# A change to a kernel

A Trainium2 kernel in raw Bass. Each change is traced through the code before it is run; then its result is given, and at the end why.

## The inputs

From the reference program:

~~~python
kernel_name = 'mk_adj_resnorm_d1_adj_256_c81e37'
~~~

The reference program's inputs, by name, type and shape:

~~~text
x: float32 [8192, 256]
adj: int32 [8192, 8192]
L0_gnn_W: float32 [256, 256]
L0_gnn_a_src: float32 [256, 1]
L0_gnn_a_dst: float32 [256, 1]
L0_gnn_W_bcdt: float32 [256, 384]
L0_gnn_b_bcdt: float32 [384]
L0_gnn_abp_w: float32 [128, 256]
L0_gnn_abp_b: float32 [256]
L0_gnn_cp_w: float32 [128, 1]
L0_gnn_cp_b: float32 [1]
L0_gnn_W_hz: float32 [256, 1024]
L0_gnn_b_hz: float32 [1024]
L0_gnn_out_w: float32 [512, 256]
L0_gnn_out_b: float32 [256]
L0_gnn_fe1_w: float32 [256, 512]
L0_gnn_fe1_b: float32 [512]
L0_gnn_fe_ln_g: float32 [512]
L0_gnn_fe_ln_b: float32 [512]
L0_gnn_fe2_w: float32 [512, 256]
L0_gnn_fe2_b: float32 [256]
L0_gnn_A: float32 [128]
L0_gnn_D: float32 [1]
L0_gnn_g1_w: float32 [512, 512]
L0_gnn_g1_b: float32 [512]
L0_gnn_g_ln_g: float32 [512]
L0_gnn_g_ln_b: float32 [512]
L0_gnn_g2_w: float32 [512, 256]
L0_gnn_g2_b: float32 [256]
L0_gnn_ln_g: float32 [256]
L0_gnn_ln_b: float32 [256]
~~~

## The kernel

This version passes the check below. Parts that the changes do not touch are left out, as marked.

~~~python
from contextlib import ExitStack
import concourse.bass as bass
from concourse import mybir
F32 = mybir.dt.float32
F32R = mybir.dt.float32r
BF16 = mybir.dt.bfloat16
I32 = mybir.dt.int32
ALU = mybir.AluOpType
ACT = mybir.ActivationFunctionType
AX = mybir.AxisListType
RED = bass.bass_isa.ReduceOp
P = 128
# ... lines 13 to 15 left out
STRIPS = 4
# ... lines 17 to 19 left out
    N, F = x.shape
    TILES = N // P
    GROUPS = N // ROWS
    FK = F // P
# ... lines 24 to 34 left out
            ident=sb("ident", [P, P]), identb=sb("identb", [P, P], BF16),
# ... lines 36 to 48 left out
def project(nc, dims, x, w, keep, wh_rows, r_row, dsh_row):
    F, TILES, FK, FE = dims["F"], dims["TILES"], dims["FK"], dims["FE"]
    SLOTS = 2
    ident, identb, s_all, d_all = keep["ident"], keep["identb"], keep["s"], keep["d"]
    q_all, f_all, ext, flag, whsum = keep["q"], keep["f"], keep["ext"], keep["flag"], keep["whsum"]
    with ExitStack() as ctx:
# ... lines 55 to 64 left out
        wh = sb("wh", [P, SLOTS, FE])
# ... lines 66 to 69 left out
        bias = sb("bias", [P, 2])
# ... lines 71 to 75 left out
        ps_w = ctx.enter_context(nc.psum_tensor("ps_w", [P, SLOTS, 512], F32))
# ... lines 77 to 106 left out
                def store(i, k):
                    sp.wait_ge(wh_ready, i * SLOTS + k + 1 + SLOTS)
                    sp.dma_start(wh_rows[bass.ds((i * SLOTS + k) * P, P), :], wh[:, k, :]).then_inc(wh_stored[k], 16)
# ... lines 110 to 219 left out
def attend(nc, dims, adj, keep, wh_rows, att_rows, r_row, dsh_row):
    F, TILES, GROUPS, FE, NCH = (dims[k] for k in ("F", "TILES", "GROUPS", "FE", "NCH"))
# ... lines 222 to 226 left out
    identb, ident = keep["identb"], keep["ident"]
    q_all, f_all, flag = keep["q"], keep["f"], keep["flag"]
    with ExitStack() as ctx:
        def sb(name, shape, dt=F32):
            return ctx.enter_context(nc.sbuf_tensor(name, shape, dt))
# ... lines 232 to 244 left out
        acc = ctx.enter_context(nc.psum_tensor("acc", [P, STRIPS, 512], F32))
        turned = ctx.enter_context(nc.psum_tensor("turned", [P, CHUNK, 1024], BF16))
# ... lines 247 to 265 left out
        with nc.Block() as block:
# ... lines 267 to 309 left out
            def _(pe):
                def turn(n, m, k):
                    if k == 0:
                        pe.wait_ge(mask_ready, n + 1)
                    pe.wait_ge(q_made, n * CHUNK + k + 1)
                    for s in range(STRIPS):
                        last = nc.tensor.transpose(turned[:, k, s * P:(s + 1) * P], mask[:, m, s, k * P:(k + 1) * P], identb[:, :])
                    last.then_inc(turn_done, 1)
                def products(n, c, g, k, first=False, final=False):
# ... lines 319 to 330 left out
                    for s in range(STRIPS):
                        cols = slice(s * P, (s + 1) * P)
                        last = nc.tensor.matmul(acc[:, s, 0:FE], q_lo[:, k, cols], g_hi[:, bass.ds(j, 1), :].rearrange("p a f -> p (a f)"),
# ... lines 334 to 385 left out
            def _(act):
# ... lines 387 to 400 left out
                def body(base, g_out=None):
                    for k in range(BODY):
                        high_part(base + k, k)
                        if g_out is not None and k == 3:
                            evacuate(g_out)
# ... lines 406 to 422 left out
def split_parts(nc, dims, keep, wh_rows, g_hi, g_lo, adj_sb):
    TILES, FE = dims["TILES"], dims["FE"]
    f_all = keep["f"]
    SLOTS, PER = 2, 4
    with ExitStack() as ctx:
# ... lines 428 to 438 left out
        with nc.Block() as block:
# ... lines 440 to 448 left out
            def _(act):
                with act.Fori(0, STEPS) as i:
                    for k in range(SLOTS):
                        act.wait_ge(rows_in[k], i * 16 + 16)
                        for t in range(PER):
                            tile = i * (SLOTS * PER) + (k * PER + t)
                            nc.scalar.activation(g_hi[:, bass.ds(tile, 1), :].rearrange("p a f -> p (a f)"), slot(k)[:, t, :], ACT.Copy,
                                                 scale=f_all[:, bass.ds(tile, 1)]).then_inc(hi_made, 1)
# ... lines 457 to 468 left out
def slow_path(nc, dims, adj, keep, wh_rows, att_rows, dsh_row, sem, sb, buf, acc, turned):
    F, TILES, FE = dims["F"], dims["TILES"], dims["FE"]
    W = CHUNK * P
    C = dims["N"] // W
    ident, s_all, ext = keep["ident"], keep["s"], keep["ext"]
# ... lines 474 to 479 left out
    mx = sb("sl_mx", [P, C])
    row = sb("sl_row", [P, 6])
    in1, in2, stored = sem("sl_in1"), sem("sl_in2"), sem("sl_stored")
# ... lines 483 to 486 left out
    turn, wt_done, prod = sem("sl_turn"), sem("sl_wt_done"), sem("sl_prod")
# ... lines 488 to 517 left out
    def tensor(pe):
        with pe.Fori(0, TILES) as t:
            with pe.Fori(0, C) as c:
                n = t * C + c
                pe.wait_ge(pick2, n + 1)
                for k in range(CHUNK):
                    last = nc.tensor.transpose(ps_t[:, k * P:(k + 1) * P], picked[:, k * P:(k + 1) * P], ident[:, :])
                last.then_inc(turn, 1)
                pe.wait_ge(wt_done, n + 1)
                for k in range(CHUNK):
                    last = nc.tensor.matmul(acc[:, 0, 0:FE], wt[:, k * P:(k + 1) * P], whc[:, k, :],
# ... lines 529 to 535 left out
    def vector(dve):
# ... lines 537 to 539 left out
        with dve.Fori(0, TILES) as t:
            with dve.Fori(0, C) as c:
                dve.wait_ge(in1, (t * C + c) * 32 + 32)
                neighbours(dsh, pick1, t * C + c + 1)
                nc.vector.tensor_reduce(mx[:, bass.ds(c, 1)], picked, AX.X, ALU.max).then_inc(max_done, 1)
            def step(i, ins):
                ins.then_inc(row_step, 1)
                dve.wait_ge(row_step, t * 6 + (i + 7))
# ... lines 548 to 555 left out
            dve.wait_ge(stored, t * 16 + 16)
            nc.vector.memset(total, 0.0).then_inc(zeroed, 1)
            with dve.Fori(0, C) as c:
                n = t * C + c
                dve.wait_ge(in2, n * 48 + 48)
                nc.vector.tensor_scalar(z, dsh, row[:, 0:1], row[:, 3:4], ALU.add, ALU.min).then_inc(z_done, 1)
                dve.wait_ge(z_done, n + 1)
                nc.vector.scalar_tensor_tensor(out=lz, in0=z, scalar=SLOPE, in1=z, op0=ALU.mult, op1=ALU.max).then_inc(lz_done, 1)
                dve.wait_ge(ex_done, n + 1)
                neighbours(ex, pick2, n + 1)
                dve.wait_ge(turn, n + 1)
# ... lines 567 to 570 left out
                nc.vector.tensor_tensor(total, total, acc[:, 0, 0:FE], ALU.add).then_inc(add_done, 1)
    return dict(sync=sync, pool=pool, tensor=tensor, scalar=scalar, vector=vector)
def fuse(nc, dims, x, w, keep, wh_rows, att_rows, out):
    F, TILES, GROUPS, FE, FK, N = (dims[k] for k in ("F", "TILES", "GROUPS", "FE", "FK", "N"))
    S = w["abp_w"].shape[0]
    DI = w["fe1_w"].shape[1]
    G1 = w["g1_w"].shape[1]
    ident, whsum = keep["ident"], keep["whsum"]
# ... lines 579 to 588 left out
    with ExitStack() as ctx:
        def sb(name, shape, dt=F32):
            return ctx.enter_context(nc.sbuf_tensor(name, shape, dt))
# ... lines 592 to 595 left out
        vec = {n: sb(n + "_bc", [P, w[n].shape[0]]) for n in spread}
        cpw = sb("cpw_bc", [P, S])
        cpb1 = sb("cpb1", [P, 1])
        d2 = sb("d2", [P, 1])
        half = sb("minus_half", [P, 1])
        prepare(nc, w, mats, bias_of, bias_at, NB, LO_ROW, hi, lo, brow, ones, vec, cpw, cpb1, d2, half)
        def rows(name, width, dt=F32):
            return sb(name, [P, STRIPS, width], dt)
        wh, xr, num = rows("wh_in", FE), rows("x_in", F), rows("att_in", FE)
        wht_hi, wht_lo = rows("wht_hi", F, F32R), rows("wht_lo", F, F32R)
        vt_hi, vt_lo = rows("vt_hi", DI, F32R), rows("vt_lo", DI, F32R)
        abt_hi, abt_lo = rows("abt_hi", S, F32R), rows("abt_lo", S, F32R)
        v, th = rows("v", DI), rows("th", DI)
        ab, e = rows("ab", S), rows("e", S)
        hs0 = rows("hs0", F)
        ha, hs, he, fused = rows("ha", F), rows("hs", F), rows("he", F), rows("fused", F)
        tg = rows("tg", F)
        cj = rows("cj", S)
        st = {n: rows("st_" + n, 6) for n in ("fe", "g", "f", "o")}
        mv = {n: rows("mv_" + n, 2) for n in ("fe", "g", "f", "o")}
        ve = {n: rows("ve_" + n, 3) for n in ("fe", "g", "f", "o")}
        sc = rows("sc", 8)
        ps = ctx.enter_context(nc.psum_tensor("ps", [P, 8, 512], F32))
        steps = ["in_wh", "in_x", "in_att",
# ... lines 620 to 623 left out
                 "t_g", "hi_g", "lo_g", "g2", "tg", "dl", "hh", "m", "f", "f_st", "f_mv", "f_ve", "f_rs", "f_nm", "f_xh", "f_g", "f_n", "y",
                 "o_st", "o_mv", "o_ve", "o_rs", "o_nm", "o_out", "settled", "stored"]
        dma_steps = ("in_wh", "in_x", "in_att", "stored")
        sems = {n: ctx.enter_context(nc.semaphore("fu_" + n)) for n in steps if n not in dma_steps}
        for n in dma_steps:
            for s in range(STRIPS):
                sems[n, s] = ctx.enter_context(nc.semaphore(f"fu_{n}{s}"))
        class Strip:
            def __init__(self, eng, g, s):
                self.eng, self.g, self.s = eng, g, s
            def need(self, *names):
                for n in names:
                    if n in dma_steps:
                        self.eng.wait_ge(sems[n, self.s], self.g * 16 + 32)
                    else:
                        self.eng.wait_ge(sems[n], self.g * STRIPS + (self.s + 1 + STRIPS))
            def free(self, *names):
                for n in names:
                    if n in dma_steps:
                        self.eng.wait_ge(sems[n, self.s], self.g * 16 + 16)
                    else:
                        self.eng.wait_ge(sems[n], self.g * STRIPS + (self.s + 1))
            def settle(self):
                self.eng.sem_inc(sems["settled"], 1)
            def done(self, name, ins):
                if name in dma_steps:
                    ins.then_inc(sems[name, self.s], 16)
                else:
                    ins.then_inc(sems[name], 1)
        with nc.Block() as block:
            @block.sync
            def _(sp):
                for n in steps:
                    if n in dma_steps:
                        for s in range(STRIPS):
                            sp.sem_inc(sems[n, s], 16)
                    else:
                        sp.sem_inc(sems[n], STRIPS)
        xg = x.rearrange("(g s p) f -> g s p f", s=STRIPS, p=P)
        whg = wh_rows.rearrange("(g s p) f -> g s p f", s=STRIPS, p=P)
        attg = att_rows.rearrange("(g s p) f -> g s p f", s=STRIPS, p=P)
        outg = out.rearrange("(g s p) f -> g s p f", s=STRIPS, p=P)
        with nc.Block() as block:
            @block.sync
            def _(sp):
                with sp.Fori(0, GROUPS) as g:
                    for s in range(STRIPS):
                        k = Strip(sp, g, s)
                        k.free("hs0", "t_wh")
                        k.done("in_wh", sp.dma_start(wh[:, s, :], whg[bass.ds(g, 1), s].rearrange("g p f -> (g p) f")))
                    for s in range(STRIPS):
                        k = Strip(sp, g, s)
                        k.free("hn", "wr")
                        k.done("in_att", sp.dma_start(num[:, s, :], attg[bass.ds(g, 1), s].rearrange("g p f -> (g p) f")))
                    for s in range(STRIPS):
# ... lines 679 to 698 stand in the diff
                        nc.tensor.matmul(o, a_hi, hi[mat][:, i, c0:c1], start=False, stop=False)
# ... lines 700 to 819 stand in the diff
            def _(pool):
                def inverse_std(k, n):
                    k.need(n + "_mv")
                    k.settle()
                    k.done(n + "_ve", nc.gpsimd.tensor_scalar(ve[n][:, k.s, 0:1], mv[n][:, k.s, 1:2], EPS, None, ALU.add))
                    k.need(n + "_ve")
                    k.done(n + "_rs", nc.gpsimd.tensor_tensor(ve[n][:, k.s, 1:2], ve[n][:, k.s, 0:1], half[:, :], ALU.pow))
                    k.need(n + "_rs")
# ... lines 828 to 954 stand in the diff
    with ExitStack() as ctx:
        def sb(name, shape, dt=F32):
            return ctx.enter_context(nc.sbuf_tensor(name, shape, dt))
        def sem(name):
            return ctx.enter_context(nc.semaphore(name))
        raw = sb("raw", [P, SLOTS, WIDE])
        braw = sb("braw", [LO_ROW + 1, NB])
        bhi = sb("bhi", [LO_ROW + 1, NB], F32R)
        small = sb("small", [P, 2])
        araw = sb("araw", [LO_ROW + 1, cpw.shape[1]])
        raw_in = [sem(f"wp_raw_in{k}") for k in range(SLOTS)]
        vec_in = sem("wp_vec_in")
        bias_in = sem("wp_bias_in")
        cleared = sem("wp_cleared")
        hi_made = sem("wp_hi_made")
        lo_made = sem("wp_lo_made")
        bias_hi = sem("wp_bias_hi")
        summed = sem("wp_summed")
        done = sem("wp_done")
        S = cpw.shape[1]
        DT = bias_at["W_bcdt"] + 2 * S
        n_vec = len(vec) + 3
        n_bias = 2 * len(mats) + 2
        with nc.Block() as block:
            @block.sync
            def _(sp):
                for i, (n, (m, k, c)) in enumerate(mats.items()):
                    if i >= SLOTS:
                        sp.wait_ge(lo_made, i - SLOTS + 1)
                    sp.dma_start(raw[:, i % SLOTS, 0:k * c].rearrange("p (k c) -> p k c", k=k),
                                 m.rearrange("(k p) c -> p k c", p=P)).then_inc(raw_in[i % SLOTS], 16)
            @block.scalar
            def _(act):
# ... lines 988 to 994 left out
                for n, t in vec.items():
                    act.dma_start(t[:, :], w[n].partition_broadcast(P)).then_inc(vec_in, 16)
                act.dma_start(cpw[:, :], w["cp_w"].rearrange("s o -> (s o)").partition_broadcast(P)).then_inc(vec_in, 16)
                act.dma_start(small[:, 0:1], w["cp_b"].partition_broadcast(P)).then_inc(vec_in, 16)
                act.dma_start(small[:, 1:2], w["D"].partition_broadcast(P)).then_inc(vec_in, 16)
                for i, (n, (m, k, c)) in enumerate(mats.items()):
                    act.wait_ge(raw_in[i % SLOTS], 16 * (i // SLOTS + 1))
                    nc.scalar.copy(hi[n][:, :, :].rearrange("p k c -> p (k c)"), raw[:, i % SLOTS, 0:k * c]).then_inc(hi_made, 1)
                act.wait_ge(summed, 2)
                act.wait_ge(cleared, 1)
                nc.scalar.copy(brow[0:1, :], braw[0:1, :]).then_inc(bias_hi, 1)
                nc.scalar.copy(bhi[LO_ROW:LO_ROW + 1, :], braw[LO_ROW:LO_ROW + 1, :]).then_inc(bias_hi, 1)
# ... lines 1007 to 1011 left out
            def _(dve):
                nc.vector.memset(ones[:, :].bitcast(F32), 1.0).then_inc(done, 1)
                for i, (n, (m, k, c)) in enumerate(mats.items()):
                    dve.wait_ge(hi_made, i + 1)
                    nc.vector.tensor_tensor(lo[n][:, :, :].rearrange("p k c -> p (k c)"), raw[:, i % SLOTS, 0:k * c],
                                            hi[n][:, :, :].rearrange("p k c -> p (k c)").bitcast(F32), ALU.subtract).then_inc(lo_made, 1)
                dve.wait_ge(bias_in, 16 * n_bias)
                for r in (0, LO_ROW):
                    nc.vector.tensor_tensor(braw[r:r + 1, DT:DT + S], braw[r:r + 1, DT:DT + S], araw[r:r + 1, :], ALU.add).then_inc(summed, 1)
                dve.wait_ge(vec_in, 16 * n_vec)
                nc.vector.tensor_scalar(cpb1[:, :], small[:, 0:1], 1.0, None, ALU.add).then_inc(done, 1)
                nc.vector.tensor_scalar(d2[:, :], small[:, 1:2], 2.0, None, ALU.mult).then_inc(done, 1)
                dve.wait_ge(bias_hi, 2)
                nc.vector.tensor_tensor(brow[LO_ROW:LO_ROW + 1, :], braw[LO_ROW:LO_ROW + 1, :], bhi[LO_ROW:LO_ROW + 1, :].bitcast(F32),
                                        ALU.subtract).then_inc(done, 1)
# ... lines 1027 to 1044 left out
~~~

## The check

Each version is built for the chip and then run in the instruction-level simulator with its race detector on. The run must end, and the outputs must be finite and agree with the reference within bounds. A version can fail by a data race, a semaphore race, a deadlock, NaN or inf, wrong values, a read of memory that it has not written, or a refusal by the build. The simulator fills memory that was never written with NaN and refuses most reads of bytes that still belong to an earlier tile. The race detector takes semaphore waits and drains, with what follows from them, as order. Queue order serves between TensorE's matmuls and transposes, except in the row-tile case below; on another engine it does not order a compute instruction's write after an earlier compute instruction's read, whatever the distance. It also counts as data races, when nothing orders them, two engines on one PSUM bank and 32-partition quadrant, reads included; two matmuls from different row tiles of one tiling mode into one bank and quadrant; and two Pool instructions in which different Q7 cores both read or both write the same 16 partitions, the cores being counted from each operand's start partition. A wait on an engine's compute instruction covers its earlier compute instructions. Most reads of SBUF or PSUM bytes last written under another tensor's name are refused, padding included.

## Change 1, to the kernel above

~~~diff
--- before.py
+++ after.py
@@ -679,20 +679,22 @@
                         k = Strip(sp, g, s)
                         k.free("y")
                         k.done("in_x", sp.dma_start(xr[:, s, :], xg[bass.ds(g, 1), s].rearrange("g p f -> (g p) f")))
+            half_of = dict(t_wh=0, fe1=1, bc=0, t_fe=1, fe2=0, t_ab=1, abp=0, t_hs0=1, hz_h=0, hz_z=1, t_u=0, out=1,
+                           t_co=0, g1=1, t_g=0, g2=1)
+            def bank(name, k):
+                return ps[:, half_of[name] * STRIPS + k.s, :]
+            def blocks(t, k, n):
+                return [t[:, k.s, i * P:(i + 1) * P] for i in range(n)]
             @block.tensor
             def _(pe):
-                place = {n: i for i, n in enumerate(
-                    ("t_wh", "fe1", "bc", "t_ab", "abp", "t_fe", "fe2", "t_hs0", "hz_h", "hz_z", "t_u", "out", "t_co", "g1", "t_g", "g2"))}
-                def bank(name, s):
-                    return ps[:, place[name] % 2 * STRIPS + s, :]
-                def turn(k, name, blocks):
-                    for i, b in enumerate(blocks):
-                        last = nc.tensor.transpose(bank(name, k.s)[:, i * P:(i + 1) * P], b, ident[:, :])
+                def turn(k, name, parts):
+                    for i, b in enumerate(parts):
+                        last = nc.tensor.transpose(bank(name, k)[:, i * P:(i + 1) * P], b, ident[:, :])
                     k.done(name, last)
                 def product(k, name, mat, left_hi, left_lo, c0=0, c1=None):
                     _, nk, nc_ = mats[mat]
                     c1 = nc_ if c1 is None else c1
-                    o = bank(name, k.s)[:, 0:c1 - c0]
+                    o = bank(name, k)[:, 0:c1 - c0]
                     nc.tensor.matmul(o, ones[:, :], brow[:, bias_at[mat] + c0:bias_at[mat] + c1], start=True, stop=False)
                     for i in range(nk):
                         a_hi, a_lo = left_hi[:, k.s, i * P:(i + 1) * P], left_lo[:, k.s, i * P:(i + 1) * P]
@@ -700,120 +702,143 @@
                         nc.tensor.matmul(o, a_hi, lo[mat][:, i, c0:c1], start=False, stop=False)
                         last = nc.tensor.matmul(o, a_lo, hi[mat][:, i, c0:c1], start=False, stop=i == nk - 1)
                     k.done(name, last)
+                def t_wh(k):
+                    k.need("in_wh")
+                    k.free("lo_g")
+                    turn(k, "t_wh", blocks(wh, k, FK))
+                def fe1(k):
+                    k.need("lo_wh")
+                    k.free("tg")
+                    product(k, "fe1", "fe1_w", wht_hi, wht_lo)
+                def bc(k):
+                    product(k, "bc", "W_bcdt", wht_hi, wht_lo)
+                def t_fe(k):
+                    k.need("fe_v")
+                    turn(k, "t_fe", blocks(v, k, DI // P))
+                def fe2(k):
+                    k.need("lo_fe", "ab")
+                    product(k, "fe2", "fe2_w", vt_hi, vt_lo)
+                def t_ab(k):
+                    turn(k, "t_ab", [ab[:, k.s, :]])
+                def abp(k):
+                    k.need("lo_ab", "he")
+                    product(k, "abp", "abp_w", abt_hi, abt_lo)
+                def t_hs0(k):
+                    k.need("hs0")
+                    turn(k, "t_hs0", blocks(hs0, k, FK))
+                def hz(k):
+                    k.need("lo_hs0")
+                    product(k, "hz_h", "W_hz", wht_hi, wht_lo, 0, DI)
+                    product(k, "hz_z", "W_hz", wht_hi, wht_lo, DI, 2 * DI)
+                def t_u(k):
+                    k.need("u")
+                    turn(k, "t_u", blocks(v, k, DI // P))
+                def out_(k):
+                    k.need("lo_u")
+                    product(k, "out", "out_w", vt_hi, vt_lo)
+                def t_co(k):
+                    k.need("hs", "ha")
+                    turn(k, "t_co", blocks(ha, k, FK) + blocks(hs, k, FK))
+                def g1(k):
+                    k.need("lo_co")
+                    product(k, "g1", "g1_w", vt_hi, vt_lo)
+                def t_g(k):
+                    k.need("g_v")
+                    turn(k, "t_g", blocks(v, k, G1 // P))
+                def g2(k):
+                    k.need("lo_g")
+                    product(k, "g2", "g2_w", vt_hi, vt_lo)
                 with pe.Fori(0, GROUPS) as g:
-                    strips = [Strip(pe, g, s) for s in range(STRIPS)]
-                    for k in strips:
-                        k.need("in_wh")
-                        k.free("lo_g")
-                        turn(k, "t_wh", [wh[:, k.s, i * P:(i + 1) * P] for i in range(FK)])
-                    for k in strips:
-                        k.need("lo_wh")
-                        k.free("tg")
-                        product(k, "fe1", "fe1_w", wht_hi, wht_lo)
-                    for k in strips:
-                        product(k, "bc", "W_bcdt", wht_hi, wht_lo)
-                    for k in strips:
-                        k.need("ab", "fe_xh")
-                        turn(k, "t_ab", [ab[:, k.s, :]])
-                    for k in strips:
-                        k.need("lo_ab")
-                        product(k, "abp", "abp_w", abt_hi, abt_lo)
-                    for k in strips:
-                        k.need("fe_v")
-                        turn(k, "t_fe", [v[:, k.s, i * P:(i + 1) * P] for i in range(DI // P)])
-                    for k in strips:
-                        k.need("lo_fe", "hs0")
-                        product(k, "fe2", "fe2_w", vt_hi, vt_lo)
-                    for k in strips:
-                        turn(k, "t_hs0", [hs0[:, k.s, i * P:(i + 1) * P] for i in range(FK)])
-                    for k in strips:
-                        k.need("lo_hs0", "he")
-                        product(k, "hz_h", "W_hz", wht_hi, wht_lo, 0, DI)
-                    for k in strips:
-                        product(k, "hz_z", "W_hz", wht_hi, wht_lo, DI, 2 * DI)
-                    for k in strips:
-                        k.need("u")
-                        turn(k, "t_u", [v[:, k.s, i * P:(i + 1) * P] for i in range(DI // P)])
-                    for k in strips:
-                        k.need("lo_u")
-                        product(k, "out", "out_w", vt_hi, vt_lo)
-                    for k in strips:
-                        k.need("hs", "ha")
-                        turn(k, "t_co", [t[:, k.s, i * P:(i + 1) * P] for t in (ha, hs) for i in range(FK)])
-                    for k in strips:
-                        k.need("lo_co")
-                        product(k, "g1", "g1_w", vt_hi, vt_lo)
-                    for k in strips:
-                        k.need("g_v")
-                        turn(k, "t_g", [v[:, k.s, i * P:(i + 1) * P] for i in range(G1 // P)])
-                    for k in strips:
-                        k.need("lo_g")
-                        product(k, "g2", "g2_w", vt_hi, vt_lo)
-            def bank_of(i, s):
-                return ps[:, i % 2 * STRIPS + s, :]
+                    a, b, c, d = (Strip(pe, g, s) for s in range(STRIPS))
+                    t_wh(a), t_wh(b), fe1(a), t_wh(c), fe1(b), t_wh(d), fe1(c), fe1(d)
+                    bc(a), bc(b), bc(c), t_fe(a), bc(d), t_fe(b)
+                    fe2(a), t_ab(a), t_fe(c), fe2(b), t_ab(b), t_fe(d), abp(a), fe2(c), t_ab(c), abp(b)
+                    t_hs0(a), fe2(d), t_ab(d), abp(c), t_hs0(b)
+                    hz(a), abp(d), t_hs0(c), hz(b), t_hs0(d), hz(c), t_u(a), hz(d), t_u(b)
+                    out_(a), t_u(c), out_(b), t_u(d), out_(c), t_co(a), out_(d), t_co(b)
+                    g1(a), t_co(c), g1(b), t_co(d), g1(c), t_g(a), g1(d)
+                    g2(a), t_g(b), g2(b), t_g(c), g2(c), t_g(d), g2(d)
             @block.scalar
             def _(act):
-                def high(k, name, src_step, dst, src, width, scale=1.0):
-                    k.need(src_step)
-                    k.done(name, nc.scalar.activation(dst[:, k.s, 0:width], src[:, 0:width], ACT.Copy, scale=scale))
-                with act.Fori(0, GROUPS) as g:
-                    strips = [Strip(act, g, s) for s in range(STRIPS)]
-                    for k in strips:
-                        k.free("hz_z")
-                        high(k, "hi_wh", "t_wh", wht_hi, bank_of(0, k.s), F)
-                    for k in strips:
-                        k.need("fe_nm")
-                        k.done("fe_xh", nc.scalar.activation(v[:, k.s, :], bank_of(1, k.s), ACT.Identity,
-                                                             scale=ve["fe"][:, k.s, 1:2], bias=ve["fe"][:, k.s, 2:3]))
-                    for k in strips:
-                        k.need("mx")
-                        k.done("e", nc.scalar.activation(e[:, k.s, :], bank_of(2, k.s)[:, 2 * S:3 * S], ACT.Exp,
-                                                         bias=sc[:, k.s, 0:1], accum_out=sc[:, k.s, 1:2]))
-                    for k in strips:
-                        high(k, "hi_ab", "t_ab", abt_hi, bank_of(3, k.s), S)
-                    for k in strips:
-                        k.need("fe_n")
-                        k.done("fe_th", nc.scalar.activation(th[:, k.s, :], v[:, k.s, :], ACT.Tanh, scale=0.5))
-                    for k in strips:
-                        high(k, "hi_fe", "t_fe", vt_hi, bank_of(5, k.s), DI, 0.5)
-                    for k in strips:
-                        high(k, "hi_hs0", "t_hs0", wht_hi, bank_of(7, k.s), F)
-                    for k in strips:
-                        k.need("fe2")
-                        k.done("he", nc.scalar.copy(he[:, k.s, :], bank_of(6, k.s)[:, 0:F]))
-                    for k in strips:
-                        k.need("hz_z", "fe_v")
-                        k.done("z_th", nc.scalar.activation(th[:, k.s, :], bank_of(9, k.s), ACT.Tanh, scale=0.5))
-                    for k in strips:
-                        k.need("fe2")
-                        high(k, "hi_u", "t_u", vt_hi, bank_of(10, k.s), DI, 0.5)
-                    for k in strips:
-                        k.need("out", "c1")
-                        k.done("hs", nc.scalar.activation(hs[:, k.s, :], bank_of(11, k.s)[:, 0:F], ACT.Copy, scale=sc[:, k.s, 4:5]))
-                    for k in strips:
-                        high(k, "hi_co", "t_co", vt_hi, bank_of(12, k.s), G1)
-                    for k in strips:
-                        k.need("g_nm")
-                        k.done("g_xh", nc.scalar.activation(v[:, k.s, :], bank_of(13, k.s), ACT.Identity,
-                                                            scale=ve["g"][:, k.s, 1:2], bias=ve["g"][:, k.s, 2:3]))
-                    for k in strips:
-                        k.need("g_n")
-                        k.done("g_th", nc.scalar.activation(th[:, k.s, :], v[:, k.s, :], ACT.Tanh, scale=0.5))
-                    for k in strips:
-                        high(k, "hi_g", "t_g", vt_hi, bank_of(14, k.s), G1, 0.5)
-                    for k in strips:
-                        k.need("g2")
-                        k.done("tg", nc.scalar.activation(tg[:, k.s, :], bank_of(15, k.s)[:, 0:F], ACT.Tanh, scale=0.5))
-                    for k in strips:
-                        k.need("f_nm")
-                        k.done("f_xh", nc.scalar.activation(fused[:, k.s, :], fused[:, k.s, :], ACT.Identity,
-                                                            scale=ve["f"][:, k.s, 1:2], bias=ve["f"][:, k.s, 2:3]))
-                    for k in strips:
-                        k.need("o_nm")
-                        k.done("o_out", nc.scalar.activation(fused[:, k.s, :], fused[:, k.s, :], ACT.Identity,
-                                                             scale=ve["o"][:, k.s, 1:2], bias=ve["o"][:, k.s, 2:3]))
-                        k.need("o_out")
-                        k.done("stored", act.dma_start(outg[bass.ds(g, 1), k.s].rearrange("g p f -> (g p) f"), fused[:, k.s, :]))
+                def high(k, name, dst, width, scale=1.0):
+                    k.need("t_" + name)
+                    k.done("hi_" + name, nc.scalar.activation(dst[:, k.s, 0:width], bank("t_" + name, k)[:, 0:width], ACT.Copy, scale=scale))
+                def normal(k, n, dst, src):
+                    k.need(n + "_nm")
+                    k.done({"fe": "fe_xh", "g": "g_xh", "f": "f_xh", "o": "o_out"}[n],
+                           nc.scalar.activation(dst, src, ACT.Identity, scale=ve[n][:, k.s, 1:2], bias=ve[n][:, k.s, 2:3]))
+                def hi_wh(k):
+                    k.free("hz_z")
+                    high(k, "wh", wht_hi, F)
+                def fe_xh(k):
+                    k.free("t_g")
+                    normal(k, "fe", v[:, k.s, :], bank("fe1", k))
+                def e_(k):
+                    k.need("mx")
+                    k.done("e", nc.scalar.activation(e[:, k.s, :], bank("bc", k)[:, 2 * S:3 * S], ACT.Exp,
+                                                     bias=sc[:, k.s, 0:1], accum_out=sc[:, k.s, 1:2]))
+                def fe_th(k):
+                    k.need("fe_n")
+                    k.done("fe_th", nc.scalar.activation(th[:, k.s, :], v[:, k.s, :], ACT.Tanh, scale=0.5))
+                def hi_fe(k):
+                    k.free("g2")
+                    high(k, "fe", vt_hi, DI, 0.5)
+                def hi_ab(k):
+                    high(k, "ab", abt_hi, S)
+                def he_(k):
+                    k.need("fe2")
+                    k.free("f")
+                    k.done("he", nc.scalar.copy(he[:, k.s, :], bank("fe2", k)[:, 0:F]))
+                def hi_hs0(k):
+                    high(k, "hs0", wht_hi, F)
+                def z_th(k):
+                    k.need("hz_z", "fe_v")
+                    k.done("z_th", nc.scalar.activation(th[:, k.s, :], bank("hz_z", k), ACT.Tanh, scale=0.5))
+                def hi_u(k):
+                    high(k, "u", vt_hi, DI, 0.5)
+                def hs_(k):
+                    k.need("out", "c1")
+                    k.done("hs", nc.scalar.activation(hs[:, k.s, :], bank("out", k)[:, 0:F], ACT.Copy, scale=sc[:, k.s, 4:5]))
+                def hi_co(k):
+                    high(k, "co", vt_hi, G1)
+                def g_xh(k):
+                    normal(k, "g", v[:, k.s, :], bank("g1", k))
+                def g_th(k):
+                    k.need("g_n")
+                    k.done("g_th", nc.scalar.activation(th[:, k.s, :], v[:, k.s, :], ACT.Tanh, scale=0.5))
+                def hi_g(k):
+                    high(k, "g", vt_hi, G1, 0.5)
+                def tg_(k):
+                    k.need("g2")
+                    k.free("m")
+                    k.done("tg", nc.scalar.activation(tg[:, k.s, :], bank("g2", k)[:, 0:F], ACT.Tanh, scale=0.5))
+                def f_xh(k):
+                    normal(k, "f", fused[:, k.s, :], fused[:, k.s, :])
+                def store(k):
+                    normal(k, "o", fused[:, k.s, :], fused[:, k.s, :])
+                    k.need("o_out")
+                    k.done("stored", act.dma_start(outg[bass.ds(k.g, 1), k.s].rearrange("g p f -> (g p) f"), fused[:, k.s, :]))
+                def body(g, tail):
+                    a, b, c, d = (Strip(act, g, s) for s in range(STRIPS))
+                    prev = [Strip(act, g - 1, s) for s in range(STRIPS)]
+                    def last(step, i):
+                        if tail:
+                            step(prev[i])
+                    hi_wh(a), hi_wh(b), hi_wh(c), hi_wh(d)
+                    fe_xh(a), fe_xh(b), fe_xh(c), fe_th(a), fe_xh(d)
+                    e_(a), fe_th(b), e_(b), last(f_xh, 0), fe_th(c), e_(c), hi_fe(a), fe_th(d), e_(d), last(f_xh, 1)
+                    hi_fe(b), he_(a), hi_ab(a), hi_fe(c), he_(b), hi_ab(b), hi_fe(d), he_(c), hi_ab(c), hi_hs0(a)
+                    he_(d), hi_ab(d), hi_hs0(b), last(f_xh, 2), z_th(a), hi_hs0(c), last(f_xh, 3), z_th(b), hi_hs0(d), z_th(c), hi_u(a), z_th(d), hi_u(b)
+                    hs_(a), hi_u(c), last(store, 0), hs_(b), hi_u(d), last(store, 1), hs_(c), hi_co(a), last(store, 2), hs_(d), hi_co(b), last(store, 3)
+                    hi_co(c), g_xh(a), hi_co(d), g_th(a), g_xh(b), g_th(b), g_xh(c), hi_g(a), g_th(c), g_xh(d)
+                    hi_g(b), tg_(a), g_th(d), hi_g(c), tg_(b), hi_g(d), tg_(c), tg_(d)
+                body(0, False)
+                with act.Fori(1, GROUPS) as g:
+                    body(g, True)
+                for s in range(STRIPS):
+                    f_xh(Strip(act, GROUPS - 1, s))
+                for s in range(STRIPS):
+                    store(Strip(act, GROUPS - 1, s))
                 for s in range(STRIPS):
                     act.wait_ge(sems["stored", s], 16 * (GROUPS + 1))
             @block.gpsimd
@@ -828,127 +853,182 @@
                     k.settle()
                     k.done(n + "_nm", nc.gpsimd.tensor_scalar(ve[n][:, k.s, 2:3], mv[n][:, k.s, 0:1], ve[n][:, k.s, 1:2], -1.0,
                                                               ALU.mult, ALU.mult))
-                with pool.Fori(0, GROUPS) as g:
-                    strips = [Strip(pool, g, s) for s in range(STRIPS)]
-                    for k in strips:
-                        inverse_std(k, "fe")
-                    for k in strips:
-                        inverse_std(k, "g")
-                    for k in strips:
-                        k.need("hs", "ha", "he")
-                        k.done("dl", nc.gpsimd.tensor_tensor(ha[:, k.s, :], ha[:, k.s, :], hs[:, k.s, :], ALU.subtract))
-                        k.done("hh", nc.gpsimd.tensor_tensor(he[:, k.s, :], he[:, k.s, :], hs[:, k.s, :], ALU.add))
-                    for k in strips:
+                def fe_n(k):
+                    k.need("fe_g")
+                    k.done("fe_n", nc.gpsimd.tensor_tensor(v[:, k.s, :], v[:, k.s, :], vec["fe_ln_b"][:, :], ALU.add))
+                def f_n(k):
+                    k.need("f_g")
+                    k.done("f_n", nc.gpsimd.tensor_tensor(fused[:, k.s, :], fused[:, k.s, :], vec["ln_b"][:, :], ALU.add))
+                def y(k):
+                    k.need("f_n", "in_x")
+                    k.done("y", nc.gpsimd.tensor_tensor(fused[:, k.s, :], fused[:, k.s, :], xr[:, k.s, :], ALU.add))
+                def differences(k):
+                    k.need("hs", "ha", "he", "t_co")
+                    k.done("dl", nc.gpsimd.tensor_tensor(ha[:, k.s, :], ha[:, k.s, :], hs[:, k.s, :], ALU.subtract))
+                    k.done("hh", nc.gpsimd.tensor_tensor(he[:, k.s, :], he[:, k.s, :], hs[:, k.s, :], ALU.add))
+                def body(g, tail):
+                    a, b, c, d = (Strip(pool, g, s) for s in range(STRIPS))
+                    prev = [Strip(pool, g - 1, s) for s in range(STRIPS)] if tail else []
+                    inverse_std(a, "fe"), inverse_std(b, "fe"), fe_n(a), inverse_std(c, "fe"), fe_n(b), inverse_std(d, "fe"), fe_n(c), fe_n(d)
+                    for k in prev:
                         inverse_std(k, "f")
-                    for k in strips:
+                    for k in prev:
+                        f_n(k), y(k)
+                    for k in prev:
                         inverse_std(k, "o")
+                    differences(a), differences(b)
+                    inverse_std(a, "g"), differences(c), inverse_std(b, "g"), differences(d), inverse_std(c, "g"), inverse_std(d, "g")
+                body(0, False)
+                with pool.Fori(1, GROUPS) as g:
+                    body(g, True)
+                prev = [Strip(pool, GROUPS - 1, s) for s in range(STRIPS)]
+                for k in prev:
+                    inverse_std(k, "f")
+                for k in prev:
+                    f_n(k), y(k)
+                for k in prev:
+                    inverse_std(k, "o")
             @block.vector
             def _(dve):
-                def low(k, name, hi_step, dst, src, hi_t, width, scale=1.0):
-                    k.need(hi_step)
-                    k.done(name, nc.vector.scalar_tensor_tensor(out=dst[:, k.s, 0:width], in0=src[:, 0:width], scalar=scale,
-                                                                in1=hi_t[:, k.s, 0:width].bitcast(F32), op0=ALU.mult, op1=ALU.subtract))
-                def moments(strips, n, src):
-                    for k in strips:
-                        k.need({"fe": "fe1", "g": "g1", "f": "f", "o": "y"}[n])
-                        k.done(n + "_st", nc.vector.bn_stats(st[n][:, k.s, :], src(k)))
-                    for k in strips:
-                        k.need(n + "_st")
-                        k.settle()
-                        k.done(n + "_mv", nc.vector.bn_aggr(mv[n][:, k.s, :], st[n][:, k.s, :]))
-                def scale_shift(strips, n, t, gain, shift):
-                    for k in strips:
-                        k.need(n + "_xh")
-                        k.done(n + "_g", nc.vector.tensor_tensor(t[:, k.s, :], t[:, k.s, :], vec[gain][:, :], ALU.mult))
-                    for k in strips:
-                        k.need(n + "_g")
-                        k.done(n + "_n", nc.vector.tensor_tensor(t[:, k.s, :], t[:, k.s, :], vec[shift][:, :], ALU.add))
-                def twice_silu(strips, n):
-                    for k in strips:
-                        k.need(n + "_th")
-                        k.done(n + "_v", nc.vector.scalar_tensor_tensor(out=v[:, k.s, :], in0=th[:, k.s, :], scalar=1.0, in1=v[:, k.s, :],
-                                                                        op0=ALU.add, op1=ALU.mult))
-                with dve.Fori(0, GROUPS) as g:
-                    strips = [Strip(dve, g, s) for s in range(STRIPS)]
-                    for k in strips:
-                        low(k, "lo_wh", "hi_wh", wht_lo, bank_of(0, k.s), wht_hi, F)
-                    moments(strips, "fe", lambda k: bank_of(1, k.s))
-                    for k in strips:
-                        k.need("bc")
-                        k.done("mx", nc.vector.tensor_reduce(sc[:, k.s, 0:1], bank_of(2, k.s)[:, 2 * S:3 * S], AX.X, ALU.max, negate=True))
-                    scale_shift(strips, "fe", v, "fe_ln_g", "fe_ln_b")
-                    for k in strips:
-                        k.need("e")
-                        k.done("es", nc.vector.reciprocal(sc[:, k.s, 2:3], sc[:, k.s, 1:2]))
-                    for k in strips:
-                        k.free("cd")
-                        k.done("cd", nc.vector.scalar_tensor_tensor(out=cj[:, k.s, :], in0=bank_of(2, k.s)[:, S:2 * S], scalar=1.0, in1=cpw[:, :],
-                                                                    op0=ALU.mult, op1=ALU.mult, accum_out=sc[:, k.s, 3:4]))
-                    for k in strips:
-                        k.need("es")
-                        k.done("ab", nc.vector.scalar_tensor_tensor(out=ab[:, k.s, :], in0=e[:, k.s, :], scalar=sc[:, k.s, 2:3],
-                                                                    in1=bank_of(2, k.s)[:, 0:S], op0=ALU.mult, op1=ALU.mult))
-                    for k in strips:
-                        k.need("cd")
-                        k.done("c1", nc.vector.tensor_tensor(sc[:, k.s, 4:5], sc[:, k.s, 3:4], cpb1[:, :], ALU.add))
-                    for k in strips:
-                        low(k, "lo_ab", "hi_ab", abt_lo, bank_of(3, k.s), abt_hi, S)
-                    twice_silu(strips, "fe")
-                    for k in strips:
-                        k.need("abp")
-                        k.done("hs0", nc.vector.tensor_tensor(hs0[:, k.s, :], bank_of(4, k.s)[:, 0:F], wh[:, k.s, 0:F], ALU.mult))
-                    for k in strips:
-                        low(k, "lo_fe", "hi_fe", vt_lo, bank_of(5, k.s), vt_hi, DI, 0.5)
-                    for k in strips:
-                        low(k, "lo_hs0", "hi_hs0", wht_lo, bank_of(7, k.s), wht_hi, F)
-                    for k in strips:
+                def low(k, name, dst, hi_t, width, scale=1.0):
+                    k.need("hi_" + name)
+                    k.done("lo_" + name, nc.vector.scalar_tensor_tensor(
+                        out=dst[:, k.s, 0:width], in0=bank("t_" + name, k)[:, 0:width], scalar=scale,
+                        in1=hi_t[:, k.s, 0:width].bitcast(F32), op0=ALU.mult, op1=ALU.subtract))
+                def moments(k, n, made, src):
+                    k.need(made)
+                    k.done(n + "_st", nc.vector.bn_stats(st[n][:, k.s, :], src))
+                def mean_var(k, n):
+                    k.need(n + "_st")
+                    k.settle()
+                    k.done(n + "_mv", nc.vector.bn_aggr(mv[n][:, k.s, :], st[n][:, k.s, :]))
+                def gain(k, n, t, by):
+                    k.need(n + "_xh")
+                    k.done(n + "_g", nc.vector.tensor_tensor(t[:, k.s, :], t[:, k.s, :], vec[by][:, :], ALU.mult))
+                def twice_silu(k, n):
+                    k.need(n + "_th")
+                    k.done(n + "_v", nc.vector.scalar_tensor_tensor(out=v[:, k.s, :], in0=th[:, k.s, :], scalar=1.0, in1=v[:, k.s, :],
+                                                                    op0=ALU.add, op1=ALU.mult))
+                def lo_wh(k):
+                    low(k, "wh", wht_lo, wht_hi, F)
+                def fe_st(k):
+                    moments(k, "fe", "fe1", bank("fe1", k))
+                def fe_mv(k):
+                    mean_var(k, "fe")
+                def fe_g(k):
+                    gain(k, "fe", v, "fe_ln_g")
+                def mx(k):
+                    k.need("bc")
+                    k.done("mx", nc.vector.tensor_reduce(sc[:, k.s, 0:1], bank("bc", k)[:, 2 * S:3 * S], AX.X, ALU.max, negate=True))
+                def c_dot(k):
+                    k.need("e")
+                    k.free("cd")
+                    k.done("cd", nc.vector.scalar_tensor_tensor(out=cj[:, k.s, :], in0=bank("bc", k)[:, S:2 * S], scalar=1.0, in1=cpw[:, :],
+                                                                op0=ALU.mult, op1=ALU.mult, accum_out=sc[:, k.s, 3:4]))
+                def ab_(k):
+                    k.done("es", nc.vector.reciprocal(sc[:, k.s, 2:3], sc[:, k.s, 1:2]))
+                    k.need("es")
+                    k.done("ab", nc.vector.scalar_tensor_tensor(out=ab[:, k.s, :], in0=e[:, k.s, :], scalar=sc[:, k.s, 2:3],
+                                                                in1=bank("bc", k)[:, 0:S], op0=ALU.mult, op1=ALU.mult))
+                def c1(k):
+                    k.need("cd")
+                    k.done("c1", nc.vector.tensor_tensor(sc[:, k.s, 4:5], sc[:, k.s, 3:4], cpb1[:, :], ALU.add))
+                def fe_v(k):
+                    twice_silu(k, "fe")
+                def lo_fe(k):
+                    low(k, "fe", vt_lo, vt_hi, DI, 0.5)
+                def lo_ab(k):
+                    low(k, "ab", abt_lo, abt_hi, S)
+                def hs0_(k):
+                    k.need("abp")
+                    k.done("hs0", nc.vector.tensor_tensor(hs0[:, k.s, :], bank("abp", k)[:, 0:F], wh[:, k.s, 0:F], ALU.mult))
+                def lo_hs0(k):
+                    low(k, "hs0", wht_lo, wht_hi, F)
+                def attention(ks):
+                    for k in ks:
                         k.need("in_att")
                         k.done("nn", nc.vector.tensor_scalar(sc[:, k.s, 5:6], num[:, k.s, F:F + 1], 0.0, None, ALU.is_equal))
-                    for k in strips:
+                    for k in ks:
                         k.need("nn")
                         k.done("ws", nc.vector.scalar_tensor_tensor(out=sc[:, k.s, 6:7], in0=sc[:, k.s, 5:6], scalar=float(N),
                                                                     in1=num[:, k.s, F:F + 1], op0=ALU.mult, op1=ALU.add))
-                    for k in strips:
+                    for k in ks:
                         k.need("ws")
                         k.done("wr", nc.vector.reciprocal(sc[:, k.s, 7:8], sc[:, k.s, 6:7]))
-                    for k in strips:
+                    for k in ks:
                         k.done("hn", nc.vector.scalar_tensor_tensor(out=ha[:, k.s, :], in0=whsum[:, :], scalar=sc[:, k.s, 5:6],
                                                                     in1=num[:, k.s, 0:F], op0=ALU.mult, op1=ALU.add))
-                    for k in strips:
+                    for k in ks:
                         k.need("wr", "hn")
                         k.done("ha", nc.vector.tensor_scalar(ha[:, k.s, :], ha[:, k.s, :], sc[:, k.s, 7:8], None, ALU.mult))
-                    for k in strips:
-                        k.need("z_th")
-                        k.done("w", nc.vector.scalar_tensor_tensor(out=v[:, k.s, :], in0=th[:, k.s, :], scalar=1.0, in1=bank_of(9, k.s),
-                                                                   op0=ALU.add, op1=ALU.mult))
-                    for k in strips:
-                        k.need("w")
-                        k.done("u", nc.vector.scalar_tensor_tensor(out=v[:, k.s, :], in0=v[:, k.s, :], scalar=d2[:, :], in1=bank_of(8, k.s),
-                                                                   op0=ALU.add, op1=ALU.mult))
-                    for k in strips:
-                        low(k, "lo_u", "hi_u", vt_lo, bank_of(10, k.s), vt_hi, DI, 0.5)
-                    for k in strips:
-                        low(k, "lo_co", "hi_co", vt_lo, bank_of(12, k.s), vt_hi, G1)
-                    moments(strips, "g", lambda k: bank_of(13, k.s))
-                    scale_shift(strips, "g", v, "g_ln_g", "g_ln_b")
-                    twice_silu(strips, "g")
-                    for k in strips:
-                        low(k, "lo_g", "hi_g", vt_lo, bank_of(14, k.s), vt_hi, G1, 0.5)
-                    for k in strips:
-                        k.need("tg", "dl")
-                        k.done("m", nc.vector.scalar_tensor_tensor(out=tg[:, k.s, :], in0=tg[:, k.s, :], scalar=1.0, in1=ha[:, k.s, :],
-                                                                   op0=ALU.add, op1=ALU.mult))
-                    for k in strips:
-                        k.need("m", "hh")
-                        k.free("stored")
-                        k.done("f", nc.vector.scalar_tensor_tensor(out=fused[:, k.s, :], in0=tg[:, k.s, :], scalar=0.5, in1=he[:, k.s, :],
-                                                                   op0=ALU.mult, op1=ALU.add))
-                    moments(strips, "f", lambda k: fused[:, k.s, :])
-                    scale_shift(strips, "f", fused, "ln_g", "ln_b")
-                    for k in strips:
-                        k.need("f_n", "in_x")
-                        k.done("y", nc.vector.tensor_tensor(fused[:, k.s, :], fused[:, k.s, :], xr[:, k.s, :], ALU.add))
-                    moments(strips, "o", lambda k: fused[:, k.s, :])
+                def u_(k):
+                    k.need("z_th")
+                    k.done("w", nc.vector.scalar_tensor_tensor(out=v[:, k.s, :], in0=th[:, k.s, :], scalar=1.0, in1=bank("hz_z", k),
+                                                               op0=ALU.add, op1=ALU.mult))
+                    k.need("w")
+                    k.done("u", nc.vector.scalar_tensor_tensor(out=v[:, k.s, :], in0=v[:, k.s, :], scalar=d2[:, :], in1=bank("hz_h", k),
+                                                               op0=ALU.add, op1=ALU.mult))
+                def lo_u(k):
+                    low(k, "u", vt_lo, vt_hi, DI, 0.5)
+                def lo_co(k):
+                    low(k, "co", vt_lo, vt_hi, G1)
+                def g_st(k):
+                    moments(k, "g", "g1", bank("g1", k))
+                def g_mv(k):
+                    mean_var(k, "g")
+                def g_gn(k):
+                    gain(k, "g", v, "g_ln_g")
+                    k.need("g_g")
+                    k.done("g_n", nc.vector.tensor_tensor(v[:, k.s, :], v[:, k.s, :], vec["g_ln_b"][:, :], ALU.add))
+                def g_v(k):
+                    twice_silu(k, "g")
+                def lo_g(k):
+                    low(k, "g", vt_lo, vt_hi, G1, 0.5)
+                def m(k):
+                    k.need("tg", "dl")
+                    k.done("m", nc.vector.scalar_tensor_tensor(out=tg[:, k.s, :], in0=tg[:, k.s, :], scalar=1.0, in1=ha[:, k.s, :],
+                                                               op0=ALU.add, op1=ALU.mult))
+                def f(k):
+                    k.need("m", "hh")
+                    k.free("stored")
+                    k.done("f", nc.vector.scalar_tensor_tensor(out=fused[:, k.s, :], in0=tg[:, k.s, :], scalar=0.5, in1=he[:, k.s, :],
+                                                               op0=ALU.mult, op1=ALU.add))
+                def f_st(k):
+                    moments(k, "f", "f", fused[:, k.s, :])
+                def f_mv(k):
+                    mean_var(k, "f")
+                def f_g(k):
+                    gain(k, "f", fused, "ln_g")
+                def o_st(k):
+                    moments(k, "o", "y", fused[:, k.s, :])
+                def o_mv(k):
+                    mean_var(k, "o")
+                def body(g, tail):
+                    a, b, c, d = (Strip(dve, g, s) for s in range(STRIPS))
+                    prev = [Strip(dve, g - 1, s) for s in range(STRIPS)]
+                    def last(step, *of):
+                        for i in of if tail else ():
+                            step(prev[i])
+                    lo_wh(a), lo_wh(b), last(m, 0), lo_wh(c), last(m, 1), lo_wh(d)
+                    fe_st(a), fe_mv(a), last(m, 2), fe_st(b), fe_mv(b), fe_g(a), fe_st(c), fe_mv(c), fe_g(b), last(m, 3)
+                    fe_st(d), fe_mv(d), fe_g(c), mx(a), last(f, 0), fe_g(d), mx(b), last(f, 1), last(f_st, 0), c_dot(a), ab_(a)
+                    mx(c), fe_v(a), last(f, 2), last(f_st, 1), last(f_mv, 0, 1), c_dot(b), ab_(b), fe_v(b), last(f, 3), mx(d), lo_fe(a)
+                    c_dot(c), ab_(c), fe_v(c), lo_fe(b), lo_ab(a), c_dot(d), ab_(d), fe_v(d), lo_fe(c), lo_ab(b), hs0_(a), lo_fe(d)
+                    lo_ab(c), hs0_(b), lo_hs0(a), lo_ab(d), hs0_(c), lo_hs0(b), hs0_(d), lo_hs0(c), lo_hs0(d)
+                    last(f_st, 2, 3), last(f_mv, 2, 3)
+                    c1(a), c1(b), c1(c), c1(d)
+                    last(f_g, 0, 1), u_(a), last(f_g, 2, 3), u_(b), lo_u(a), attention([a, b]), u_(c), lo_u(b), u_(d)
+                    lo_u(c), attention([c, d]), lo_u(d), last(o_st, 0), last(o_mv, 0), lo_co(a), last(o_st, 1), last(o_mv, 1), lo_co(b), lo_co(c)
+                    last(o_st, 2), last(o_mv, 2), g_st(a), g_mv(a), lo_co(d), last(o_st, 3), last(o_mv, 3)
+                    g_gn(a), g_st(b), g_mv(b), g_v(a), g_gn(b), g_st(c), g_mv(c), g_v(b), lo_g(a), g_gn(c), g_st(d), g_mv(d), g_v(c), lo_g(b), g_gn(d)
+                    g_v(d), lo_g(c), lo_g(d)
+                body(0, False)
+                with dve.Fori(1, GROUPS) as g:
+                    body(g, True)
+                prev = [Strip(dve, GROUPS - 1, s) for s in range(STRIPS)]
+                for step in (m, f, f_st, f_mv, f_g, o_st, o_mv):
+                    for k in prev:
+                        step(k)
 def prepare(nc, w, mats, bias_of, bias_at, NB, LO_ROW, hi, lo, brow, ones, vec, cpw, cpb1, d2, half):
     WIDE = max(k * c for _, k, c in mats.values())
     SLOTS = 2
~~~

### Trace

1. The hunks in order.
 - Bank helpers: `place`, `bank_of` become `half_of`, `bank(name, k)`, bank = `half_of*4 + s` of `ps` (8 banks).
 - PE body: one step per strip, now interleaved over strips a to d.
 - ACT: same steps interleaved, with `f_xh` and `store` of the previous group as `last(...)`, group 0 peeled, `Fori(1, GROUPS)`, then an epilogue.
 - Pool: takes over `fe_n`, `f_n`, `y`; `differences` gains `t_co`; steps f and o belong to group g-1.
 - DVE: interleaved, with m, f, f_st, f_mv, f_g, o_st, o_mv of group g-1 inside body g, then an epilogue.

2. Banks. Strip 0 uses bank 0 for t_wh, bc, fe2, abp, hz_h, t_u, t_co, t_g, and bank 4 for the others. Does each overwrite follow its readers?
 - `t_wh` frees lo_g; `fe1` needs lo_wh and frees tg; bc follows fe1's lo_wh wait.
 - `t_fe` needs fe_v, which comes after fe_n, fe_g, fe_xh and fe_st. `fe2` needs lo_fe and ab, and ab follows c_dot, which waited for e.
 - `t_ab` follows fe2's lo_fe wait. `abp` needs lo_ab and he. `t_hs0` needs hs0; hz needs lo_hs0.
 - t_u needs u, out needs lo_u, t_co needs hs, g1 needs lo_co, t_g needs g_v, g2 needs lo_g.
 
 Every overwrite is covered.

3. Do ACT and DVE meet in one bank, reads included? The low parts wait for the high parts. `fe_xh` waits for fe_nm, made from fe_st. On bc the chain is mx, `k.need("mx")` in e_, then `k.need("e")` in c_dot. On hz_z, w waits for z_th. On g1, g_xh waits for g_nm. No pair is open.

4. SBUF reuse across groups.
 - `v`: fe_xh has `k.free("t_g")`, and t_g followed g_v and g_th.
 - `vt_hi`: hi_fe has `k.free("g2")`. `wht_hi`: hi_wh frees hz_z.
 - `he`: he_ frees f, and f waited for hh.
 - `tg`: `k.free("m")` alone would leave f's read of tg open. ACT had already waited for f of the same strip and group in he_, which closes it.
 - `ha`: hn of group g follows f(g-1), which waited for m. m waited for dl, and dl waited for t_co.
 - `fused`: f has `k.free("stored")`, with value (g-1)*16+16 for the previous strip, so it waits for group g-2's store.

5. Counts. Each name is incremented by one engine in the order a, b, c, d. At g=1 the tail's need for strip 2 of group 0 is 0*4 + (2+1+4) = 7, from an initial 4. The final stored wait is 16*(GROUPS+1) = initial 16 plus 16 per group. These agree. For the sync queue, `in_x(g)` waits for y(g-1), produced in Pool body g, before in_wh(g+1) is needed. That closes.

6. Queue cycles: group 0. With `tail` false, no f or o step stands in any body. PE, ACT and DVE advance by strip: DVE reaches lo_hs0(c) once ACT has done hi_hs0(c), whose t_hs0(c) follows hz(a) and abp(d). abp(d) needs lo_ab(d), earlier on DVE. Group 0's body advances this way.

7. Queue cycles: g=1, opening. m0 to m3 need tg and dl of group 0, both finished in body 0. fe_g(a) needs fe_xh(a), which needs inverse_std(a) on Pool, after fe_mv(a). Pool's inverse_std(b) comes before fe_n(a), and DVE has fe_mv(b) before fe_g(a). inverse_std(c) needs fe_mv(c), which precedes fe_g(b). fe_xh(d) needs inverse_std(d) after fe_n(b), and fe_mv(d) precedes fe_g(c). All of it moves.

8. g=1, middle. mx(d) needs bc(d), behind t_fe(a) on PE, which needs fe_v(a), earlier on DVE. lo_fe(a) needs hi_fe(a), which on ACT stands behind `last(f_xh, 0)`. That needs f_nm strip 0, from f_mv strip 0. DVE issues `last(f_mv, 0, 1)` before lo_fe(a), and Pool needs only fe_n(c) and fe_n(d) first. lo_fe(b) stands behind `last(f_xh, 1)`, also satisfied by f_mv strip 1. f_nm now stands at 4+2 = 6.

9. Is the same true of strips 2 and 3? ACT's order is:
 `he_(d), hi_ab(d), hi_hs0(b), last(f_xh, 2), z_th(a), hi_hs0(c), last(f_xh, 3), ...`
 DVE's order is:
 `lo_ab(c), hs0_(b), lo_hs0(a), lo_ab(d), hs0_(c), lo_hs0(b), hs0_(d), lo_hs0(c), lo_hs0(d)`
 and only then
 `last(f_st, 2, 3), last(f_mv, 2, 3)`.
 - ACT at f_xh strip 2: `k.need(n + "_nm")` waits for f_nm >= 7, and it stands at 6.
 - Pool raises f_nm to 7 in inverse_std(prev 2, "f"), whose first line `k.need(n + "_mv")` waits for f_mv >= 7. f_mv stands at 6 after strips 0 and 1.
 - DVE raises f_mv to 7 only after lo_hs0(c) and lo_hs0(d).
 - DVE at lo_hs0(c): `k.need("hi_" + name)` waits for hi_hs0 >= 1*4+2+5 = 11. ACT has issued only a and b of this group, so it stands at 4+4+2 = 10.
 - ACT issues hi_hs0(c) only after f_xh strip 2.

10. Can another increment break this? f_mv is incremented only by `mean_var` on DVE, and f_nm only by Pool's inverse_std. hi_hs0 is incremented only by `high` on ACT. An engine's queue is in order, and a blocked wait blocks what follows it, so neither ACT nor DVE can pass. PE continues at most to its next need: hz(b) is possible, t_hs0(d) is possible since hs0_(d) was done, and hz(c) waits for lo_hs0(c). Pool waits for f_mv. All four stop.

11. Remaining places. The o steps: store 0 on ACT needs o_nm, from o_mv strip 0. DVE issues that after lo_u(d), which needs hi_u(d), and hi_u(d) stands after `last(store, 0)` and hs_(b) on ACT. This is a second cycle of the same form: store(0) before hi_u(d) on ACT, lo_u(d) before o_mv strip 0 on DVE. It is met later than step 9's.

12. Weighing. Banks, buffers and counts close. The cycle of step 9 is fixed by program order and happens on every schedule in the first trip of `Fori(1, GROUPS)`. It requires GROUPS of at least 2; a loop over groups with a tail implies more than one. Nothing earlier gives a race or a wrong value. The forecast is that ACT, DVE, Pool and PE wait on each other for ever in group 1.

Verdict before the run: it deadlocks (chance of passing: 4 in 100).

### Result

The version deadlocked.

~~~text
DeadlockException: Deadlock detected!
simulate(): machine quiescent with 45 timeline(s) still parked — deadlock:
  core 0 I-3129: parked on SemWait { wait: SyncWait { sync_type: semaphore, id: 199, ant_name: Some("fu_lo_hs0"), wait_mode: sem_ge_reg, wait_value: None, wait_reg: Some("PE_tmp_2928") }, receive_overhead_ns: 29 }
  core 0 I-3147: park
~~~

## Trying a fix

Step 9 found it: I-3129, whose register is `PE_tmp_2928`, parks on `fu_lo_hs0`, id 199; the cut message hides the other parked waits. The repair must issue `f_mv` 2, 3 before `lo_hs0(c)`, and, for step 11's slip, every `o_mv` before the low part behind its store.

~~~diff
--- before.py
+++ after.py
@@ -1015,10 +1015,10 @@
                     mx(c), fe_v(a), last(f, 2), last(f_st, 1), last(f_mv, 0, 1), c_dot(b), ab_(b), fe_v(b), last(f, 3), mx(d), lo_fe(a)
                     c_dot(c), ab_(c), fe_v(c), lo_fe(b), lo_ab(a), c_dot(d), ab_(d), fe_v(d), lo_fe(c), lo_ab(b), hs0_(a), lo_fe(d)
+                    last(f_st, 2, 3), last(f_mv, 2, 3)
                     lo_ab(c), hs0_(b), lo_hs0(a), lo_ab(d), hs0_(c), lo_hs0(b), hs0_(d), lo_hs0(c), lo_hs0(d)
-                    last(f_st, 2, 3), last(f_mv, 2, 3)
                     c1(a), c1(b), c1(c), c1(d)
                     last(f_g, 0, 1), u_(a), last(f_g, 2, 3), u_(b), lo_u(a), attention([a, b]), u_(c), lo_u(b), u_(d)
-                    lo_u(c), attention([c, d]), lo_u(d), last(o_st, 0), last(o_mv, 0), lo_co(a), last(o_st, 1), last(o_mv, 1), lo_co(b), lo_co(c)
-                    last(o_st, 2), last(o_mv, 2), g_st(a), g_mv(a), lo_co(d), last(o_st, 3), last(o_mv, 3)
+                    lo_u(c), attention([c, d]), last(o_st, 0), last(o_mv, 0), lo_u(d), last(o_st, 1), last(o_mv, 1), lo_co(a)
+                    last(o_st, 2), last(o_mv, 2), lo_co(b), last(o_st, 3), last(o_mv, 3), lo_co(c), g_st(a), g_mv(a), lo_co(d)
                     g_gn(a), g_st(b), g_mv(b), g_v(a), g_gn(b), g_st(c), g_mv(c), g_v(b), lo_g(a), g_gn(c), g_st(d), g_mv(d), g_v(c), lo_g(b), g_gn(d)
                     g_v(d), lo_g(c), lo_g(d)
~~~

`f_mv` 2 and 3 need only `f` 2 and 3, already issued, so `f_xh` can precede `hi_hs0(c)`. Each `o_mv` needs its `y`, fed by `f_g`, and now precedes `lo_u(d)`, `lo_co(a)`, `lo_co(b)` or `lo_co(c)`, so all four stores can pass. The order of each name's increments is unchanged. The remaining risk is a race or a cycle in later groups that this deadlock hid; none shows in the printed waits. Chance of passing: 87 in 100.

The patched version passed the check.

The pass bears out that moving the DVE steps removes the wait cycles. The run tested both moves together, so neither is proven alone, and the patched version was not run on a chip. "need only `f` 2 and 3" skips `f_st`, which moves along. "must issue `f_mv` 2, 3 before `lo_hs0(c)`" is too strict for strip 3: `f_xh` 3 stands after `hi_hs0(c)` on ACT, so `f_mv` 3 had only to precede `lo_hs0(d)`. The patch cures the fault: `f_st` and `f_mv` of strips 2 and 3 no longer stand behind the `lo_hs0` steps, nor any `o_mv` behind the low part that needs what ACT issues after its store. For the cycles through `f_xh` and the stores, ACT's order, with these later, was another place.

## Why change 1 failed

The deciding rule is that each engine passes its waits in program order, so a producer never runs when its own queue must first wait for work that the consumer's engine issues after the consumer. Before the change, every f and o step stood in its own group's stage order, after the steps that fed it. The Trainium skill, "Debugging Trainium Hangs", names unsatisfiable waits as a cause of hangs, so a chip would hang too.

The trace in hindsight. The trace's verdict was right, and step 9 decided it.

Step 5, "Each name is incremented by one engine", is false: `self.eng.sem_inc(sems["settled"], 1)` runs on DVE and Pool, and sync adds the initial `STRIPS`. Step 10, "incremented only by `mean_var` on DVE", and its like claims for `f_nm` and `hi_hs0`, leave out that same sync increment. The counts used include it and hold.

Step 11's second cycle is real in the code, though the first deadlock kept it from showing. The trace missed others:
- Store 1 stands before `hi_co(a)` on ACT, and `o_mv` 1 after `lo_co(a)` on DVE.
- Store 2 stands before `hi_co(b)`, and `o_mv` 2 after `lo_co(b)`.
- Store 3 stands before `hi_co(c)`, and `o_mv` 3 after `lo_co(c)`.
- One more runs through Pool: `g_xh(a)` before `hi_co(d)` on ACT, Pool's `inverse_std` "o" of strip 3 before "g", and `o_mv` 3 after `lo_co(d)` on DVE.

The patched version removes all of these.

Step 12's "implies more than one" group was a guess; the deadlock likely settles it. Its forecast that four engines "wait on each other" is false for PE: the cycle runs through ACT, Pool and DVE, and PE, whose wait on `fu_lo_hs0` the message shows, is only held up behind DVE.

To carry over. When steps are moved or interleaved in in-order engine queues, follow each wait through every engine that must feed it, and check that no producer stands behind a step that needs, directly or through other engines, something later on the waiting engine's queue.
